# A change to a kernel

A Trainium2 kernel in raw Bass. Each change is traced through the code before it is run; then its result is given, and at the end why.

## The inputs

From the reference program:

~~~python
kernel_name = 'mk_hybrid_d1_jaxref_r8_b96e72'
~~~

The reference program's inputs, by name, type and shape:

~~~text
L0_attn_a_input_data: float32 [16, 256, 128]
L0_attn_a_qk: float32 [128, 128]
L0_attn_a_ov: float32 [128, 128]
L0_attn_b_ln1_g: float32 [128]
L0_attn_b_ln1_b: float32 [128]
L0_attn_b_w_in: float32 [128, 512]
L0_attn_b_w_conv: float32 [256, 4]
L0_attn_b_b_conv: float32 [256]
L0_attn_b_w_xproj: float32 [256, 96]
L0_attn_b_w_dt: float32 [64, 256]
L0_attn_b_b_dt: float32 [256]
L0_attn_b_A_log: float32 [256, 16]
L0_attn_b_Dp: float32 [256]
L0_attn_b_w_out: float32 [256, 128]
L0_attn_b_ln2_g: float32 [128]
L0_attn_b_ln2_b: float32 [128]
L0_attn_b_w_ff1: float32 [128, 512]
L0_attn_b_b_ff1: float32 [512]
L0_attn_b_w_ff2: float32 [512, 128]
L0_attn_b_b_ff2: float32 [128]
L0_ffn_Wg: float32 [128, 8]
L0_ffn_W1: float32 [8, 128, 256]
L0_ffn_W2: float32 [8, 256, 128]
~~~

## The kernel

This version passes the check below. Parts that the changes do not touch are left out, as marked.

~~~python
from contextlib import ExitStack
import concourse.bass as bass
from concourse import mybir
P = 128
ALU = mybir.AluOpType
ACT = mybir.ActivationFunctionType
AX = mybir.AxisListType.X
F32 = mybir.dt.float32
BF16 = mybir.dt.bfloat16
I32 = mybir.dt.int32
EPS = 1e-5
MASKED = -1e30
DIGITS = 15
class Chain:
    def __init__(self, eng, sem):
        self.eng, self.sem = eng, sem
        self.base, self.i, self.per, self.trips, self.k = 0, None, 0, 0, 0
    def loop(self, i, per, trips):
        self.base += self.k
        self.i, self.per, self.trips, self.k = i, per, trips, 0
    def end(self):
        assert self.k == self.per, (self.k, self.per)
        self.base += self.per * self.trips
        self.i, self.k = None, 0
    def step(self, ins):
        ins.then_inc(self.sem, 1)
        self.k += 1
    def wait(self):
        at = self.base + self.k
        self.eng.wait_ge(self.sem, at if self.i is None else self.i * self.per + at)
    def link(self, ins):
        self.step(ins)
        self.wait()
def hybrid_kernel(nc, x_in, qk, ov, ln1_g, ln1_b, w_in, w_conv, b_conv, w_xproj, w_dt, b_dt, A_log, Dp, w_out,
                  ln2_g, ln2_b, w_ff1, b_ff1, w_ff2, b_ff2, Wg, W1, W2, out, normed_rows, routed_out):
    B, S, D = x_in.shape
    T = B * S
    NT = T // P
    E = Wg.shape[1]
# ... lines 40 to 42 left out
    RT = (T + E * (P - 1)) // P
    DI, TAPS = w_conv.shape
    NB = DI // P
    N = A_log.shape[1]
    R = w_dt.shape[0]
    FF = w_ff1.shape[1]
    FFC = FF // P
    G = 512
    NG = T // G
    GT = G // P
# ... lines 53 to 62 stand in the diff
        def sem(name):
            return ctx.enter_context(nc.semaphore(name))
        bank = [ctx.enter_context(nc.psum_tensor(f"bank{k}", [P, 512], F32)) for k in range(4)]
        decay_ps = ctx.enter_context(nc.psum_tensor("decay_ps", [P, 2, NB, G], F32))
        bank += [decay_ps[:, s, b, :] for s in range(2) for b in range(NB)]
        bank = [b[:, :] for b in bank]
        X = sb("X", [P, NT, D])
        r_delta = sb("r_delta", [P, NB, T])
        r_du = sb("r_du", [P, NB, T])
        r_xm = sb("r_xm", [P, NB, T])
        r_zs = sb("r_zs", [P, NB, T])
        delta, du, xm, zs = r_delta, r_du, r_xm, r_zs
# ... lines 75 to 91 left out
        def carve(at, *shape):
            n = 1
            for k in shape:
                n *= k
            names = " ".join("abcd"[:len(shape)])
            v = work[:, at:at + n]
            if len(shape) > 1:
                v = v.rearrange(f"p ({names}) -> p {names}", **dict(zip("abcd", shape)))
            return v
# ... lines 101 to 116 left out
        first = carve(3712, E * NT // 2).bitcast(BF16).rearrange("p (e j) -> p e j", e=E)
# ... lines 118 to 125 left out
        tile_no = carve(3904, NT).bitcast(I32)
        tile_b = carve(3936, NT // 2).bitcast(BF16)
        place_b = carve(3968, NT // 2).bitcast(BF16)
# ... lines 129 to 144 stand in the diff
        ones_b = sb("ones_b", [P, P], BF16)
        not_before_b = sb("not_before_b", [P, P], BF16)
        flag_b = sb("flag_b", [P, E, NT], BF16)
# ... lines 148 to 150 left out
        kk = sb("kk", [P, RT, E])
        source = sb("source", [P, RT], I32)
# ... lines 153 to 159 left out
        base = sb("base", [P, 3])
# ... lines 161 to 183 left out
        rinv = sb("rinv", [P, 2, 2])
        Wg_s = sb("Wg_s", [P, E])
        g1, b1 = sb("g1", [P, 1]), sb("b1", [P, 1])
# ... lines 187 to 193 stand in the diff
        bconv_s = sb("bconv_s", [P, NB])
        wconv_s = sb("wconv_s", [P, TAPS])
        wx_s = sb("wx_s", [P, NB, R + 2 * N])
        wdt_s = sb("wdt_s", [R, DI])
        bdt_s = sb("bdt_s", [P, NB])
        Aneg = sb("Aneg", [P, NB, N])
# ... lines 200 to 216 stand in the diff
        s_attn_w = sem("s_attn_w")
        s_weights = sem("s_weights")
        s_experts = [sem(f"s_experts{n}") for n in range(2)]
# ... lines 220 to 273 left out
        m_x1 = sem("m_x1")
        m_xc = sem("m_xc")
        m_z_ps = sem("m_z_ps")
# ... lines 277 to 297 stand in the diff
        p_out_ps = sem("p_out_ps")
        p_xa = sem("p_xa")
# ... lines 300 to 308 left out
        def col(v, axis=1):
            return v.unsqueeze(axis)
        def over_tiles(v):
            return col(v, 2).broadcast_to([P, E, NT])
        def over_experts(v):
# ... lines 314 to 329 stand in the diff
        def _(sp):
            for q in range(4):
                a, b = q * NT // 4, (q + 1) * NT // 4
                sp.dma_start(X[:, a:b, :], x_tiles[:, a:b, :]).then_inc(s_x[q], 16)
            sp.dma_start(qk_s[:, :], qk).then_inc(s_attn_w, 16)
            sp.dma_start(ov_s[:, :], ov).then_inc(s_attn_w, 16)
            def experts(n):
                sp.dma_start(W1s, W1.rearrange("e d f -> d e f")).then_inc(s_experts[n], 16)
                for c in range(FC):
                    sp.dma_start(W2s[:, :, c, :], W2[:, c * P:(c + 1) * P, :].rearrange("e p d -> p e d")).then_inc(
                        s_experts[n], 16)
            experts(0)
            def ld(dst, src):
                sp.dma_start(dst, src).then_inc(s_weights, 16)
            with nc.allow_non_contiguous_dma(reason="small weights"):
                ld(Wg_s[:, :], Wg)
                for v, w in ((g1, ln1_g), (b1, ln1_b), (g2, ln2_g), (b2, ln2_b)):
                    ld(v[:, :], w.rearrange("(p a) -> p a", a=1))
                ld(win_s[:, :], w_in)
                ld(wconv_row[0:1, :, :], w_conv.rearrange("(a c) k -> a k c", a=1))
                ld(wconv_s[:, :], w_conv[P:2 * P, :])
                ld(bconv_s[:, :], b_conv.rearrange("(b p) -> p b", p=P))
                ld(wx_s[:, :, :], w_xproj.rearrange("(b p) r -> p b r", p=P))
                ld(wdt_s[:, :], w_dt)
                ld(bdt_s[:, :], b_dt.rearrange("(b p) -> p b", p=P))
# ... lines 355 to 363 stand in the diff
                sp.dma_start(normed_rows.rearrange("(j p) d -> p j d", p=P), XN).then_inc(f.kept, 16)
            def routed_tiles(f):
                def store(i):
                    sp.wait_ge(f.y, i + 2)
                    sp.dma_start(rows(routed_out, i), ry).then_inc(f.stored, 16)
                sp.sem_inc(f.stored, 16)
                with sp.Fori(0, RT // 3) as i:
# ... lines 371 to 377 stand in the diff
            for g in range(NG):
                a, b = g * GT, (g + 1) * GT
                sp.wait_ge(ffn[1].added, g + 1)
                sp.dma_start(out_tiles[:, a:b, :], X[:, a:b, :]).then_inc(s_out, 16)
            sp.wait_ge(s_out, 16 * NG)
        @block.gpsimd
        def _(pool):
            ch = Chain(pool, g_chain)
            def slot_tables():
                pool.iota(places, [[1, P], [0, R8]], base=0, channel_multiplier=0,
                          allow_small_or_imprecise_dtypes=True).then_inc(s_tables, 1)
                pool.iota(tiles_k, [[1, RT], [0, R8]], base=0, channel_multiplier=0,
                          allow_small_or_imprecise_dtypes=True).then_inc(s_tables, 1)
            ch.step(pool.memset(ident[:, :], 0.0))
            ch.link(pool.memset(mask[:, :], 0.0))
            ch.step(pool.affine_select(out=ident[:, :], in_=ident[:, :], compare_op=ALU.not_equal, fill=1.0, base=0,
                                       pattern=[[-1, P]], channel_multiplier=1))
# ... lines 395 to 407 stand in the diff
            ch.step(pool.memset(ones_e[:, :], 1.0))
            ch.step(pool.memset(ones_b[:, :], 1.0))
            ch.step(pool.memset(ones_row[:, :], 1.0))
            ch.step(pool.memset(one_c[:, :], 1.0))
            ch.step(pool.iota(em8[:, :, :], [[1, E], [0, NT]], base=-E, channel_multiplier=0,
                              allow_small_or_imprecise_dtypes=True))
            slot_tables()
            ch.step(pool.iota(below[:, :], [[1, 3]], base=-3, channel_multiplier=0,
                              allow_small_or_imprecise_dtypes=True))
            ch.step(pool.iota(tiles_j[:, :], [[1, NT]], base=0, channel_multiplier=0,
# ... lines 418 to 424 left out
            ch.step(pool.affine_select(out=not_before_b[:, :], in_=not_before_b[:, :], compare_op=ALU.is_ge,
                                       fill=0.0, base=0, pattern=[[-1, P]], channel_multiplier=1))
# ... lines 427 to 429 left out
            ch.step(pool.affine_select(out=blocks, in_=blocks, compare_op=ALU.is_ge, fill=0.0, base=0,
                                       pattern=[[-pairs, P // pairs], [0, pairs]], channel_multiplier=1))
            ch.wait()
            ch.step(pool.affine_select(out=blocks, in_=blocks, compare_op=ALU.is_ge, fill=0.0, base=pairs - 1,
# ... lines 434 to 440 stand in the diff
                for i in range(RT // 3):
                    if i > 1:
                        pool.wait_ge(f.x_ps, i - 1)
                    for s in range(3):
                        k = i * 3 + s
                        pool.indirect_dma_start(out=xin[:, i % 2, s, :], out_offset=None, in_=normed_rows,
                                                in_offset=bass.IndirectOffsetOnAxis(ap=source[:, k:k + 1],
                                                                                    axis=0)).then_inc(f.loaded[i % 2], 16)
                pool.wait_ge(f.stored, 16 * (RT // 3 + 1))
                for j in range(NT):
                    pool.indirect_dma_start(out=Y[:, j, :], out_offset=None, in_=routed_out,
                                            in_offset=bass.IndirectOffsetOnAxis(ap=pos[:, j:j + 1],
# ... lines 453 to 477 stand in the diff
                pool.tensor_tensor(xt, xt, xa, ALU.add).then_inc(d_xa, 1)
                apart(pool, d_xa, g * 2 + 1)
                pool.tensor_tensor(xt, xt, col(bff2_s[:, :]).broadcast_to([P, GT, D]), ALU.add).then_inc(d_xa, 1)
            slot_tables()
            routed(ffn[1])
        @block.scalar
        def _(act):
# ... lines 485 to 492 stand in the diff
                    return not isinstance(n, int) or 0 <= n + c + k < B
                if has(-1):
                    act.wait_ge(a_pT_ps, n + c)
                    A(pT_a[:, 1 - s], bank[7 - s][:, 0:384], ACT.Copy).then_inc(a_pT, 1)
                if has(0):
                    act.wait_ge(a_max, (n * 2) + (2 * c + 2))
                    A(pr_a[:, s, 0:P], sc_a[:, s, 0:P], ACT.Exp, scale=-1.0, bias=nmax[:, s, 0:1],
                      accum_out=psum_e[:, s, 0:1])
                    A(pr_a[:, s, P:P + S], sc_a[:, s, P:P + S], ACT.Exp, scale=-1.0, bias=nmax[:, s, 1:2],
                      accum_out=psum_e[:, s, 1:2]).then_inc(a_exp, 1)
                if has(1):
                    act.wait_ge(a_uv_ps, n + (c + 2))
                    A(uv_a[:, 1 - s, 0:S], bank[3 - s][:, 0:S], ACT.Copy).then_inc(a_uv, 1)
# ... lines 506 to 513 left out
            def normed_tokens(f):
                for g in range(NG):
# ... lines 516 to 518 left out
                    A(xsT[:, g % 2], bank[g % 4], ACT.Copy).then_inc(f.turn.xT, 1)
            def route_ffn(f):
                act.wait_ge(f.shifted, 1)
                A(pe, pe, ACT.Exp).then_inc(f.exps, 1)
                act.wait_ge(f.hot_tile, 1)
                A(tile_ids[:, 0], hot_tile, ACT.Copy, scale=rows_p[:, 0:1]).then_inc(f.tile_ids, 1)
                act.preload_act_table(ACT.Gelu)
                def tiles(i):
                    for s in range(3):
                        act.wait_ge(f.h_ps, i * 3 + (s + 1))
                        A(rhT[:, s], bank[s][:, 0:F], ACT.Gelu).then_inc(f.h, 1)
# ... lines 530 to 533 left out
            act.wait_ge(s_weights, 16 * (N_WEIGHTS - 1))
# ... lines 535 to 537 left out
            def second_block(g):
                act.wait_ge(m_conv, g + 1)
                A(xm[:, 1, g * G:(g + 1) * G], conv_sum[:, g % 2], ACT.Silu, bias=bconv_s[:, 1:2]).then_inc(m_x1, 1)
            for g in range(NG):
                at = slice(g * G, (g + 1) * G)
                act.wait_ge(m_xc_ps, g + 1)
                A(xm[:, 0, at], bank[2], ACT.Silu, bias=bconv_s[:, 0:1]).then_inc(m_xc, 1)
                if g > 1:
                    act.wait_ge(m_x1, g - 1)
                act.wait_ge(m_x1_ps, g + 1)
                A(conv_sum[:, g % 2], bank[X1_BANK[g % 2]], ACT.Copy, scale=wconv_s[:, PAD:TAPS]).then_inc(m_taps, 1)
# ... lines 549 to 556 left out
            act.sem_inc(m_delta, 2)
            with act.Fori(0, NG // 2) as i:
                ch.loop(i, 2 * (NB + 1), NG // 2)
                for s in range(2):
                    apart(act, m_delta, i * 2 + (s + 1))
                    act.wait_ge(m_raw_ps, i * 2 + (s + 1))
                    for b in range(NB):
                        ch.step(A(ln_part[s][:, b], bank[4 + 2 * s + b], ACT.Abs, bias=bdt_s[:, b:b + 1]))
                    for b in range(NB):
                        last = A(pos_part[s][:, b], bank[4 + 2 * s + b], ACT.Relu, bias=bdt_s[:, b:b + 1])
                    last.then_inc(m_raw, 1)
                    ch.wait()
# ... lines 569 to 591 stand in the diff
                        j = i * (2 * GT) + (s * GT + q)
                        last = A(XA[:, bass.ds(j, 1), :], X[:, bass.ds(j, 1), :], ACT.Identity,
                                 scale=rs[:, bass.ds(j, 1)], bias=nmr[:, bass.ds(j, 1)])
# ... lines 595 to 597 left out
            def hidden(g):
                for c in range(FFC):
                    act.wait_ge(d_h_ps, g * FFC + (c + 1))
                    A(hT[:, c], bank[2 + c], ACT.Gelu_apprx_tanh, bias=bff1_s[:, c:c + 1]).then_inc(d_h, 1)
            def normed_group(g):
                act.wait_ge(f.logits, g + 1)
                act.wait_ge(f.turn.ps, g + 2)
                A(xsT[:, 1], bank[6], ACT.Copy).then_inc(f.turn.xT, 1)
            act.sem_inc(f.logits, 1)
# ... lines 607 to 613 left out
        def _(dve):
# ... lines 615 to 651 left out
            def attend(n, c=0):
# ... lines 653 to 662 left out
                if has(2):
                    dve.wait_ge(a_xT_ps, n + (c + 3))
                    V.tensor_copy(xT_a[:, s], bank[s][:, 0:S]).then_inc(a_xT, 1)
# ... lines 666 to 700 left out
            def route_ffn(f, n):
# ... lines 702 to 704 left out
                V.tensor_tensor(pe, logits, over_experts(tl), ALU.subtract).then_inc(f.shifted, 1)
# ... lines 706 to 708 left out
                V.tensor_tensor(prob, pe, over_experts(tl), ALU.mult).then_inc(f.to_turn, 1)
# ... lines 710 to 746 left out
                V.tensor_tensor(thr_row.bitcast(I32), low[:, 0:1].broadcast_to([P, P]),
                                high[:, :].broadcast_to([P, P]), ALU.bitwise_or).then_inc(f.to_turn, 1)
# ... lines 749 to 802 left out
                V.tensor_tensor(tile_ids[:, 1], hot_tile, each(tiles_j[:, :]), ALU.mult).then_inc(f.tile_ids, 1)
# ... lines 804 to 809 left out
                V.tensor_tensor(source[:, :], ktab[:, :], bank[2][:, 0:RT], ALU.add).then_inc(f.source, 1)
# ... lines 811 to 816 left out
                V.scalar_tensor_tensor(out=etab[:, :], in0=three[:, :, 1], scalar=float(E), in1=three[:, :, 0],
                                       op0=ALU.mult, op1=ALU.add).then_inc(f.routed, 1)
# ... lines 819 to 846 left out
            dve.wait_ge(s_weights, 16 * (N_WEIGHTS - 1))
            dve.wait_ge(s_conv_ps, 1)
            V.tensor_tensor(wfold[:, :, 0:P], col(win_s[:, 0:P]).broadcast_to([P, TAPS, P]),
                            bank[6].rearrange("p (k c) -> p k c", k=TAPS), ALU.mult).then_inc(s_prepared, 1)
            for b in range(NB):
                V.tensor_scalar(diagD[:, b, :], ident[:, :], Dp_s[:, b:b + 1], None, ALU.mult).then_inc(
# ... lines 853 to 865 left out
            def turned_group(g):
                dve.wait_ge(m_turn.ps, g + 1)
                V.tensor_scalar(xaT[:, g * GB:(g + 1) * GB, PAD:SP_], bank[0].rearrange("p (q t) -> p q t", q=GB),
                                g1[:, 0:1], b1[:, 0:1], ALU.mult, ALU.add).then_inc(m_turn.xT, 1)
# ... lines 870 to 895 left out
                normed_group(g + 1)
                later_taps(g - 1)
# ... lines 898 to 970 stand in the diff
                    dve.wait_ge(p_xl, i * 2 + (s + 1))
                    dve.wait_ge(p_out_ps, i * 2 + (s + 1))
                    xa = XA[:, bass.ds(i * (2 * GT) + s * GT, GT), :]
                    V.tensor_tensor(xa, xa, bank[s].rearrange("p (q d) -> p q d", q=GT), ALU.add).then_inc(p_xa, 1)
                    apart(dve, p_xa, i * 2 + (s + 3))
                    for q in range(GT):
                        ch.step(tile_stats(XA, i * (2 * GT) + (s * GT + q)))
            ch.end()
# ... lines 979 to 984 left out
            def turned_group(g):
                dve.wait_ge(d_turn.ps, g + 1)
                V.tensor_scalar(xsT[:, 0], bank[0], g2[:, 0:1], b2[:, 0:1], ALU.mult, ALU.add).then_inc(
                    d_turn.xT, 1)
            f = ffn[1]
            def dense_out(g, more):
# ... lines 991 to 1002 left out
                dve.sem_inc(s_passed, 1)
# ... lines 1004 to 1017 left out
            for g in range(NG):
                gathered_group(ffn[1], g)
                dve.sem_inc(ffn[1].added, 1)
        @block.tensor
        def _(pe_):
            mm, tr = nc.tensor.matmul, nc.tensor.transpose
            pe_.wait_ge(s_first_const, 1)
            pe_.wait_ge(s_attn_w, 32)
            pe_.sem_inc(a_fin, 2)
# ... lines 1027 to 1069 left out
            pe_.wait_ge(s_weights, 16 * (N_WEIGHTS - 1))
# ... lines 1071 to 1091 left out
            def route_ffn(f, n):
# ... lines 1093 to 1097 left out
                for k in range(DIGITS):
                    pe_.wait_ge(f.flags, k + 1)
                    mm(bank[3][:, 0:3], same_expert[:, :], n_reached[:, :], start=True, stop=True).then_inc(
                        f.counts, 1)
                pe_.wait_ge(f.to_turn, 2)
                tr(bank[4][:, 0:P], thr_row, ident[:, :]).then_inc(f.turned, 1)
# ... lines 1104 to 1106 left out
                mm(bank[0][:, 0:E * NT], not_before_b[:, :], flags, start=True, stop=False).then_inc(f.counts, 1)
                pe_.wait_ge(f.flags, DIGITS + 2)
                mm(bank[0][:, 0:E * NT], ones_b[:, :], over_tiles(cnt_b[:, :]), start=False, stop=True).then_inc(
# ... lines 1110 to 1112 left out
                mm(bank[0][:, 0:E * NT], not_before_b[:, :], flags, start=True, stop=True).then_inc(f.counts, 1)
# ... lines 1114 to 1123 left out
                pe_.sem_inc(f.y, 1)
# ... lines 1125 to 1154 left out
                pe_.wait_ge(f.y, RT // 3 + 1)
# ... lines 1156 to 1161 left out
            pe_.wait_ge(s_prepared, 1 + NB)
# ... lines 1163 to 1167 left out
            pe_.sem_inc(m_xc, 1)
            pe_.sem_inc(m_z, 1)
            def in_proj(g):
# ... lines 1171 to 1180 left out
                mm(bank[X1_BANK[g % 2]], win_s[:, P:2 * P], xaT[:, seqs, PAD:SP_], start=True,
                   stop=True).then_inc(m_x1_ps, 1)
                pe_.wait_ge(m_z, g + 1)
                for b in range(NB):
                    last = mm(bank[4 + b], win_s[:, DI + b * P:DI + (b + 1) * P], xaT[:, seqs, PAD:SP_],
                              start=True, stop=True)
                last.then_inc(m_z_ps, 1)
            turned_group(m_turn, 0)
            for g in range(NG):
# ... lines 1190 to 1266 stand in the diff
                for s in range(2):
                    pe_.wait_ge(p_yg, i * 2 + (s + 1))
                    for q in range(GT):
                        for b in range(NB):
                            last = mm(bank[s][:, q * P:(q + 1) * P], ygs[:, s, b, q * P:(q + 1) * P], wout_s[:, b, :],
                                      start=(b == 0), stop=(b == NB - 1))
                    last.then_inc(p_out_ps, 1)
            pe_.sem_inc(d_x, 1)
            def dense(g, more, behind):
# ... lines 1276 to 1284 left out
                for q in range(GT):
                    for c in range(FFC):
                        if q == 0:
                            pe_.wait_ge(d_h, g * FFC + (c + 1))
# ... lines 1289 to 1293 left out
            def normed_group(g):
                pe_.wait_ge(ffn[1].turn.xs, g + 1)
                for q in range(GT):
                    last = tr(bank[6][:, q * P:(q + 1) * P], XN[:, g * GT + q, :], ident[:, :])
                last.then_inc(ffn[1].turn.ps, 1)
            def logits(g):
                pe_.wait_ge(ffn[1].turn.xT, g + 1)
                for q in range(GT):
# ... lines 1302 to 1307 stand in the diff
            for g in range(2, NG - 1):
                dense(g, True, 2)
# ... lines 1310 to 1339 left out
~~~

## The check

Each version is built for the chip and then run in the instruction-level simulator with its race detector on. The run must end, and the outputs must be finite and agree with the reference within bounds. A version can fail by a data race, a semaphore race, a deadlock, NaN or inf, wrong values, a read of memory that it has not written, or a refusal by the build. The simulator fills memory that was never written with NaN and refuses most reads of bytes that still belong to an earlier tile.

## Change 1, to the kernel above

~~~diff
--- before.py
+++ after.py
@@ -53,10 +53,10 @@
     GB = G // S
     PAD = TAPS - 1
     SP_ = S + PAD
-    BC3 = 3 * 2 * N
+    PR = R + 2 * N
     R8 = 8
     LOW = 6
-    assert NT * E == 256 and RT % 6 == 3 and BC3 == 96 and S == 2 * P
+    assert NT * E == 256 and RT % 6 == 3 and FF == 2 * DI and TAPS == GT and S == 2 * P
     with ExitStack() as ctx:
         def sb(name, shape, dt=F32):
             return ctx.enter_context(nc.sbuf_tensor(name, shape, dt))
@@ -129,16 +129,12 @@
         W1x = carve(0, 3, F)
         rhT = carve(768, 3, F)
         ry = carve(1536, 3, P)
-        dtT = carve(0, 2, G)
-        bcr = carve(1024, 1, G)
-        bc_hi = carve(1536, G // 2).bitcast(BF16)[R:R + 2 * N]
-        bc_lo = carve(1792, G // 2).bitcast(BF16)[R:R + 2 * N]
+        proj = carve(0, 2, G)
         pos_part = [carve(4096, NB, G), carve(2048, NB, G)]
         ln_part = [carve(5120, NB, G), carve(3072, NB, G)]
         xaT = carve(2048, B, SP_)
         h = carve(0, 4, NB, G)
-        dBu1 = carve(4096, NB, G)
-        C_bc = carve(5120, 2, G)
+        decay = carve(4096, 2, NB, G)
         hT = carve(2048, FFC, G)
         ygs = carve(2048, 2, NB, G)
         ident = sb("ident", [P, P])
@@ -187,7 +183,12 @@
         g2, b2 = sb("g2", [P, 1]), sb("b2", [P, 1])
         win_s = sb("win_s", [P, 2 * DI])
         wfold = sb("wfold", [P, TAPS, DI])
-        dBu = [wfold[:, :, :].rearrange("p k c -> p (k c)").rearrange("p (b t) -> p b t", b=NB), dBu1]
+        dBuT1 = sb("dBuT1", [P, GT, DI])
+        dBuT = [wfold, dBuT1]
+        duT = sb("duT", [P, 2, GT - 1, DI])
+        C_bc2 = sb("C_bc2", [P, 2, G])
+        C_bc = [C_bc2[:, 0], C_bc2[:, 1], win_s[:, :]]
+        B_T = sb("B_T", [P, NT, N])
         tables = wfold[:, :, :].rearrange("p k c -> p (k c)")
         places = tables[:, 0:P * R8 // 2].bitcast(BF16).rearrange("p (s r) -> p s r", r=R8)
         tiles_k = tables[:, P * R8 // 2:(P + RT) * R8 // 2].bitcast(BF16).rearrange("p (k r) -> p k r", r=R8)
@@ -200,17 +201,16 @@
         Dp_s = sb("Dp_s", [P, NB])
         diagD = sb("diagD", [P, NB, P])
         wout_s = sb("wout_s", [P, NB, D])
-        wff1_s = sb("wff1_s", [P, FF])
+        wff = sb("wff", [P, 2, FF])
+        wff1_s = wff[:, 0]
+        wff2_s = wff[:, 1].rearrange("p (c d) -> p c d", c=FFC)
+        yT = wff[:, :, :].rearrange("p a (k d) -> p (a k) d", d=DI)
         bff1_s = sb("bff1_s", [P, FFC])
-        wff2_s = sb("wff2_s", [P, FFC, D])
         bff2_s = sb("bff2_s", [P, D])
         ones_row = sb("ones_row", [1, P])
-        pick = sb("pick", [BC3, 2 * N, P], BF16)
-        pick_one = sb("pick_one", [BC3, 2 * N], BF16)
-        bc_parts = sb("bc_parts", [BC3, T], BF16)
         s_first_const = sem("s_first_const")
         s_const = sem("s_const")
-        s_pick = sem("s_pick")
+        s_ff = sem("s_ff")
         s_tables = sem("s_tables")
         s_passed = sem("s_passed")
         s_x = [sem(f"s_x{q}") for q in range(4)]
@@ -277,21 +277,27 @@
         m_z = sem("m_z")
         m_dt_ps = sem("m_dt_ps")
         m_dt = sem("m_dt")
-        m_bc_read = sem("m_bc_read")
-        m_bc = sem("m_bc")
+        m_bt_ps = sem("m_bt_ps")
+        m_bt = sem("m_bt")
+        s_c_rows = [sem(f"s_c_rows{s}") for s in range(2)]
         m_raw_ps = sem("m_raw_ps")
         m_raw = sem("m_raw")
         m_soft = sem("m_soft")
         m_delta = sem("m_delta")
         m_du = sem("m_du")
-        c_B = sem("c_B")
-        c_C = sem("c_C")
+        c_zero = sem("c_zero")
+        c_uT_ps = sem("c_uT_ps")
+        c_uT = sem("c_uT")
+        c_scaled = sem("c_scaled")
+        c_scaled_last = sem("c_scaled_last")
         c_dBu = sem("c_dBu")
         c_decay = sem("c_decay")
         c_h = sem("c_h")
-        c_C_sb = sem("c_C_sb")
+        s_C = [sem(f"s_C{k}") for k in range(3)]
         c_hC = sem("c_hC")
         c_y = sem("c_y")
+        c_yT = sem("c_yT")
+        c_yd = sem("c_yd")
         c_gated = sem("c_gated")
         p_yg = sem("p_yg")
         p_xl = sem("p_xl")
@@ -314,16 +320,23 @@
             return col(v, 1).broadcast_to([P, E, NT])
         def by_tile(v):
             return v.rearrange("p e j -> p j e")
-        def tokens_of(g, n):
-            return bass.ds(g * G + n // N * G, G)
+        c_rows = routed_out[0:N * T // D, :].rearrange("(n a) d -> n (a d)", n=N)
+        STEPS = NG * N
+        def tokens_of(g):
+            return slice(g * G, (g + 1) * G)
         def rows(routed, i):
             return routed[bass.ds(i * (3 * P), 3 * P), :].rearrange("(k p) d -> p k d", p=P)
         def apart(eng, semaphore, value):
             eng.wait_ge(semaphore, value)
             eng.sem_inc(s_passed, 1)
         block = ctx.enter_context(nc.Block())
-        N_WEIGHTS = 20
+        N_WEIGHTS = 18
         X1_BANK = (3, 1)
+        SUM_LAG = 3
+        DU_TURNS = (9, 11, 13, 15)
+        Y_LAG = 2
+        Y_TURNS = (4, 6)
+        GATES = (4, 6)
         FIRST = 1
         ATT_LOOP = (B - 4) // 2
         @block.sync
@@ -355,9 +368,7 @@
                 ld(Aneg[:, :, :], A_log.rearrange("(b p) n -> p b n", p=P))
                 ld(Dp_s[:, :], Dp.rearrange("(b p) -> p b", p=P))
                 ld(wout_s[:, :, :], w_out.rearrange("(b p) d -> p b d", p=P))
-                ld(wff1_s[:, :], w_ff1)
                 ld(bff1_s[:, :], b_ff1.rearrange("(c p) -> p c", p=P))
-                ld(wff2_s[:, :, :], w_ff2.rearrange("(c p) d -> p c d", p=P))
                 ld(bff2_s[:, :], b_ff2.rearrange("(a d) -> a d", a=1).broadcast_to([P, D]))
             def keep_normed(f):
                 sp.wait_ge(f.turn.xs, NG)
@@ -371,7 +382,19 @@
                     store(i)
             keep_normed(ffn[0])
             routed_tiles(ffn[0])
-            sp.wait_ge(c_gated, NG + 1)
+            for g in range(NG):
+                sp.wait_ge(m_dt, g + 1)
+                sp.dma_start(c_rows[:, tokens_of(g)], proj[R + N:PR, g % 2]).then_inc(s_c_rows[g % 2], 16)
+            for s in range(2):
+                sp.wait_ge(s_c_rows[s], 16 * NG // 2)
+            for m in range(STEPS):
+                g, n = m // N, m % N
+                if m > 2:
+                    sp.wait_ge(c_hC, m - 2)
+                sp.dma_start(C_bc[m % 3], c_rows[n:n + 1, tokens_of(g)].broadcast_to([P, G])).then_inc(s_C[m % 3], 16)
+            sp.wait_ge(c_yd, 2 * NG)
+            sp.dma_start(wff1_s, w_ff1).then_inc(s_ff, 16)
+            sp.dma_start(wff2_s, w_ff2.rearrange("(c p) d -> p c d", p=P)).then_inc(s_ff, 16)
             experts(1)
             keep_normed(ffn[1])
             routed_tiles(ffn[1])
@@ -395,13 +418,6 @@
             ch.link(pool.affine_select(out=mask[:, P:S], in_=mask[:, P:S], compare_op=ALU.is_ge, fill=MASKED, base=0,
                                        pattern=[[-1, P]], channel_multiplier=1))
             pool.sem_inc(s_first_const, 1)
-            ch.link(pool.memset(pick_one[:, :], 0.0))
-            for part in range(3):
-                last = pool.affine_select(out=pick_one[:, :], in_=pick_one[:, :], compare_op=ALU.not_equal, fill=1.0,
-                                          base=-2 * N * part, pattern=[[-1, 2 * N]], channel_multiplier=1)
-                if part < 2:
-                    ch.link(last)
-            last.then_inc(s_pick, 1)
             ch.step(pool.memset(not_before_b[:, :], -1.0))
             ch.step(pool.memset(resets[:, :, :], 1.0))
             ch.step(pool.memset(padded[:, :], 0))
@@ -434,7 +450,6 @@
                                        pattern=[[pairs, P // pairs], [0, pairs]], channel_multiplier=-1))
             ch.wait()
             pool.sem_inc(s_const, 1)
-            pool.sem_inc(c_hC, 2)
             def routed(f):
                 pool.wait_ge(f.source, 1)
                 pool.wait_ge(f.kept, 16)
@@ -453,25 +468,11 @@
                                                                                 axis=0)).then_inc(
                                                 f.gathered[j // GT], 16)
             routed(ffn[0])
-            def softplus(i, s, last):
-                at = bass.ds(i * (2 * G) + s * G, G)
-                pool.wait_ge(m_soft, i * 2 + (s + 1))
-                pool.tensor_tensor(delta[:, :, at], pos_part[s], ln_part[s], ALU.add).then_inc(m_delta, 1)
-                if not last:
-                    pool.wait_ge(m_delta, i * 2 + (s + 3))
-                    pool.tensor_tensor(du[:, :, at], delta[:, :, at], xm[:, :, at], ALU.mult).then_inc(m_du, 1)
-            with pool.Fori(0, NG // 2 - 1) as i:
-                for s in range(2):
-                    softplus(i, s, False)
-            for s in range(2):
-                softplus(NG // 2 - 1, s, True)
-            with pool.Fori(0, NG) as g:
-                for n in range(N):
-                    s = n % 2
-                    pool.wait_ge(c_h, g * N + (n + 3))
-                    pool.wait_ge(c_C_sb, g * N + (n + 1))
-                    pool.tensor_tensor(h[:, n % 4], h[:, n % 4], col(C_bc[:, s]).broadcast_to([P, NB, G]),
-                                       ALU.mult).then_inc(c_hC, 1)
+            for m in range(STEPS):
+                pool.wait_ge(c_h, m + 1)
+                pool.wait_ge(s_C[m % 3], 16 * (m // 3 + 1))
+                pool.tensor_tensor(h[:, m % 4], h[:, m % 4], col(C_bc[m % 3]).broadcast_to([P, NB, G]),
+                                   ALU.mult).then_inc(c_hC, 1)
             pool.wait_ge(p_xa, NG + 2)
             with pool.Fori(0, NG) as g:
                 xt, xa = X[:, bass.ds(g * GT, GT), :], XA[:, bass.ds(g * GT, GT), :]
@@ -485,8 +486,6 @@
             ch = Chain(act, a_chain)
             A = nc.scalar.activation
             act.preload_act_table(ACT.Exp)
-            act.wait_ge(s_pick, 1)
-            A(pick[:, :, :], col(pick_one[:, :], 2).broadcast_to([BC3, 2 * N, P]), ACT.Copy).then_inc(s_pick, 1)
             def attend(n, c=0):
                 s = (n + c) % 2 if isinstance(n, int) else c % 2
                 def has(k):
@@ -569,23 +568,50 @@
                     ch.link(A(ln_part[s], ln_part[s], ACT.Exp, scale=-1.0))
                     A(ln_part[s], ln_part[s], ACT.Ln, bias=one_c[:, 0:1]).then_inc(m_soft, 1)
             ch.end()
-            act.wait_ge(m_delta, NG + 1)
-            with act.Fori(0, NG) as g:
-                for n in range(N):
-                    s = n % 2
-                    apart(act, c_h, g * N + (n + 1))
-                    for b in range(NB):
-                        d = delta[:, b, bass.ds(g * G, G)].rearrange("p (q t) -> p q t", q=GB)[:, :, 1:S]
-                        o = decay_ps[:, s, b, :].rearrange("p (q t) -> p q t", q=GB)[:, :, 1:S]
-                        last = A(o, d, ACT.Exp, scale=Aneg[:, b, n:n + 1])
-                    last.then_inc(c_decay, 1)
-                    act.wait_ge(c_C, g * N + (n + 1))
-                    act.wait_ge(c_hC, g * N + (n + 1))
-                    A(C_bc[:, s], bank[3], ACT.Copy).then_inc(c_C_sb, 1)
+            act.wait_ge(m_bt, NG)
+            act.wait_ge(m_delta, NG + 2)
+            def turned_du(g, k):
+                act.wait_ge(c_uT_ps, g * GT + (k + 1))
+                A(duT[:, g % 2, k], bank[3][:, 0:DI], ACT.Copy).then_inc(c_uT, 1)
+            def turned_y(g):
+                act.wait_ge(c_y, (g + 1) * N)
+                if g > 0:
+                    act.wait_ge(c_yd, NB * g)
+                A(yT[:, 0:2], bank[0].rearrange("p (k d) -> p k d", k=2), ACT.Copy)
+                A(yT[:, 2:4], bank[1].rearrange("p (k d) -> p k d", k=2), ACT.Copy).then_inc(c_yT, 1)
+            def scaled(m):
+                g, n = m // N, m % N
+                if m > 1:
+                    act.wait_ge(c_dBu, m - 1)
+                if n == 0:
+                    act.wait_ge(c_uT, (g + 1) * (GT - 1))
+                for k in range(GT - 1):
+                    last = A(dBuT[m % 2][:, k, :], duT[:, g % 2, k], ACT.Copy, scale=B_T[:, g * GT + k, n:n + 1])
+                last.then_inc(c_scaled, 1)
+            for k in range(GT - 1):
+                turned_du(0, k)
+            scaled(0)
+            act.wait_ge(c_zero, 1)
+            for m in range(STEPS):
+                g, n = m // N, m % N
+                if m > 1:
+                    act.wait_ge(c_h, m - 1)
+                for b in range(NB):
+                    d = delta[:, b, tokens_of(g)].rearrange("p (q t) -> p q t", q=GB)[:, :, 1:S]
+                    o = decay[:, m % 2, b, :].rearrange("p (q t) -> p q t", q=GB)[:, :, 1:S]
+                    last = A(o, d, ACT.Exp, scale=Aneg[:, b, n:n + 1])
+                last.then_inc(c_decay, 1)
+                if m + 1 < STEPS:
+                    scaled(m + 1)
+                if g + 1 < NG and n in DU_TURNS[0:GT - 1]:
+                    turned_du(g + 1, DU_TURNS.index(n))
+                if g > 0 and n == Y_LAG:
+                    turned_y(g - 1)
+            turned_y(NG - 1)
             with act.Fori(0, NG // 2) as i:
                 for s in range(2):
                     if s == 0:
-                        act.wait_ge(c_gated, NG + 1)
+                        act.wait_ge(c_gated, NB * NG)
                     apart(act, p_xa, i * 2 + (s + 1))
                     A(ygs[:, s], xm[:, :, bass.ds(i * (2 * G) + s * G, G)], ACT.Copy).then_inc(p_yg, 1)
                     for q in range(GT):
@@ -898,73 +924,61 @@
             turned_group(NG - 1)
             later_taps(NG - 2)
             later_taps(NG - 1)
-            def inner(i, s):
-                dve.wait_ge(m_dt_ps, i * 2 + (s + 1))
-                V.tensor_copy(dtT[0:R, s], bank[s][0:R, :]).then_inc(m_dt, 1)
-                at = bass.ds(i * (2 * G) + s * G, G)
-                bc, rest = bank[s][R:R + 2 * N, :], bcr[R:R + 2 * N, 0]
-                ch.link(V.tensor_copy(bc_hi[:, :], bc))
-                ch.step(V.tensor_copy(bc_parts[0:2 * N, at], bc_hi[:, :]))
-                V.tensor_tensor(rest, bc, bc_hi[:, :], ALU.subtract).then_inc(m_bc_read, 1)
-                dve.wait_ge(m_bc_read, i * 2 + (s + 3))
-                ch.link(V.tensor_copy(bc_lo[:, :], rest))
-                ch.step(V.tensor_copy(bc_parts[2 * N:4 * N, at], bc_lo[:, :]))
-                V.tensor_tensor(bc_parts[4 * N:6 * N, at], rest, bc_lo[:, :], ALU.subtract).then_inc(m_bc, 1)
-                dve.wait_ge(m_bc, i * 2 + (s + 1))
-            def delta_x(g):
-                at = bass.ds(g * G, G)
+            def projected(g):
+                dve.wait_ge(m_dt_ps, g + 1)
+                if g > 1:
+                    dve.wait_ge(m_raw_ps, g - 1)
+                    dve.wait_ge(m_bt_ps, g - 1)
+                    dve.wait_ge(s_c_rows[g % 2], 16 * (g // 2))
+                V.tensor_copy(proj[0:PR, g % 2], bank[g % 2][0:PR, :]).then_inc(m_dt, 1)
+            def soft(g):
+                at = tokens_of(g)
+                dve.wait_ge(m_bt_ps, g + 1)
+                V.tensor_copy(B_T[:, g * GT:(g + 1) * GT, :],
+                              bank[2 + g % 2][:, 0:GT * PR].rearrange("p (q r) -> p q r", r=PR)[:, :, R:R + N]).then_inc(
+                                  m_bt, 1)
+                dve.wait_ge(m_soft, g + 1)
+                V.tensor_tensor(delta[:, :, at], pos_part[g % 2], ln_part[g % 2], ALU.add).then_inc(m_delta, 1)
                 dve.wait_ge(m_delta, g + 3)
                 V.tensor_tensor(du[:, :, at], delta[:, :, at], xm[:, :, at], ALU.mult).then_inc(m_du, 1)
-            with dve.Fori(0, NG // 2) as i:
-                ch.loop(i, 2 * 4, NG // 2)
-                for s in range(2):
-                    inner(i, s)
-            ch.end()
-            dve.wait_ge(m_raw, NG + 2)
-            V.memset(decay_ps[:, :, :, 0:G:S], 0.0).then_inc(c_h, 1)
-            dve.wait_ge(c_h, 1)
-            dve.sem_inc(c_h, 1)
-            dve.sem_inc(c_dBu, 1)
-            dve.sem_inc(c_gated, 1)
-            def times_B(g, n):
-                m = g * N + n
-                dve.wait_ge(c_h, m + 1)
-                dve.wait_ge(c_B, m + 1)
-                V.tensor_tensor(dBu[n % 2], du[:, :, tokens_of(g, n)], col(bank[2]).broadcast_to([P, NB, G]),
-                                ALU.mult).then_inc(c_dBu, 1)
-            def scan(g, n):
-                m = g * N + n
-                dve.wait_ge(c_dBu, m + 2)
+            for g in range(NG):
+                projected(g)
+                if g > 0:
+                    soft(g - 1)
+            soft(NG - 1)
+            V.memset(decay[:, :, :, 0:G:S], 0.0).then_inc(c_zero, 1)
+            for s in range(2):
+                dve.wait_ge(s_c_rows[s], 16 * NG // 2)
+            def scaled_last(m):
+                g, n = m // N, m % N
+                if n == 0:
+                    dve.wait_ge(c_uT_ps, (g + 1) * GT)
+                V.tensor_scalar(dBuT[m % 2][:, GT - 1, :], bank[2][:, 0:DI],
+                                B_T[:, g * GT + GT - 1, n:n + 1], None, ALU.mult).then_inc(c_scaled_last, 1)
+            def scan(m):
+                dve.wait_ge(c_dBu, m + 1)
                 dve.wait_ge(c_decay, m + 1)
-                dve.wait_ge(c_y, m + 1)
-                V.tensor_tensor_scan(h[:, n % 4].rearrange("p b t -> p (b t)"),
-                                     decay_ps[:, n % 2].rearrange("p b t -> p (b t)"),
-                                     dBu[n % 2].rearrange("p b t -> p (b t)"), 0.0, ALU.mult, ALU.add).then_inc(c_h, 1)
-            def gated(g):
-                dve.wait_ge(c_y, g * N + (N + 4))
-                at = tokens_of(g, 0)
-                for b in range(NB):
-                    last = V.tensor_tensor(xm[:, b, at], bank[b], zs[:, b, at], ALU.mult)
-                last.then_inc(c_gated, 1)
-            dve.wait_ge(m_du, NG - 2)
-            times_B(0, 0)
-            delta_x(NG - 2)
-            for n in range(2):
-                times_B(0, n + 1)
-                scan(0, n)
-                if n == 0:
-                    delta_x(NG - 1)
-            dve.wait_ge(m_du, NG)
-            with dve.Fori(0, NG - 1) as g:
-                for n in range(2, N + 2):
-                    times_B(g, n + 1)
-                    scan(g, n)
-                gated(g)
-            for n in range(2, N):
-                if n + 1 < N:
-                    times_B(NG - 1, n + 1)
-                scan(NG - 1, n)
-            gated(NG - 1)
+                if m > 3:
+                    dve.wait_ge(c_y, m - 3)
+                V.tensor_tensor_scan(h[:, m % 4].rearrange("p b t -> p (b t)"),
+                                     decay[:, m % 2].rearrange("p b t -> p (b t)"),
+                                     decay_ps[:, m % 2].rearrange("p b t -> p (b t)"), 0.0, ALU.mult,
+                                     ALU.add).then_inc(c_h, 1)
+            def gated(g, b):
+                dve.wait_ge(c_yd, NB * g + (b + 1))
+                V.tensor_tensor(xm[:, b, tokens_of(g)], bank[3], zs[:, b, tokens_of(g)], ALU.mult).then_inc(c_gated, 1)
+            dve.wait_ge(m_bt, NG)
+            for m in range(2):
+                scaled_last(m)
+            for m in range(STEPS):
+                g, n = m // N, m % N
+                scan(m)
+                if m + 2 < STEPS:
+                    scaled_last(m + 2)
+                if g > 0 and n in GATES:
+                    gated(g - 1, GATES.index(n))
+            for b in range(NB):
+                gated(NG - 1, b)
             with dve.Fori(0, NG // 2) as i:
                 ch.loop(i, 2 * GT, NG // 2)
                 for s in range(2):
@@ -1190,77 +1204,97 @@
                 in_proj(g)
             pe_.wait_ge(m_xc, NG + 1)
             pe_.wait_ge(m_conv, NG)
-            pe_.sem_inc(m_bc_read, 2)
             pe_.sem_inc(m_raw, 2)
-            def project(i, s):
-                at = bass.ds(i * (2 * G) + s * G, G)
-                pe_.wait_ge(m_x1, i * 2 + (s + 1))
-                pe_.wait_ge(m_bc_read, i * 2 + (s + 1))
+            def project(g):
+                pe_.wait_ge(m_x1, g + 1)
+                if g > 1:
+                    pe_.wait_ge(m_dt, g - 1)
                 for b in range(NB):
-                    last = mm(bank[s][0:R + 2 * N, :], wx_s[:, b, :], xm[:, b, at], start=(b == 0),
+                    last = mm(bank[g % 2][0:PR, :], wx_s[:, b, :], xm[:, b, tokens_of(g)], start=(b == 0),
                               stop=(b == NB - 1))
                 last.then_inc(m_dt_ps, 1)
-            def to_raw(i, s):
+            def to_raw(g):
                 pe_.wait_ge(m_z, NG + 1)
-                pe_.wait_ge(m_dt, i * 2 + (s + 1))
-                pe_.wait_ge(m_raw, i * 2 + (s + 1))
+                pe_.wait_ge(m_dt, g + 1)
+                pe_.wait_ge(m_raw, g + 1)
                 for b in range(NB):
-                    last = mm(bank[4 + 2 * s + b], wdt_s[:, b * P:(b + 1) * P], dtT[0:R, s], start=True, stop=True)
+                    last = mm(bank[4 + g % 2 * 2 + b], wdt_s[:, b * P:(b + 1) * P], proj[0:R, g % 2], start=True,
+                              stop=True)
                 last.then_inc(m_raw_ps, 1)
-            def projections(i, more):
-                project(i, 1)
-                to_raw(i, 0)
-                if more:
-                    project(i + 1, 0)
-                to_raw(i, 1)
-            project(0, 0)
-            with pe_.Fori(0, NG // 2 - 1) as i:
-                projections(i, True)
-            projections(NG // 2 - 1, False)
-            pe_.wait_ge(s_pick, 2)
-            pe_.wait_ge(m_bc, NG)
-            pe_.wait_ge(m_bc_read, NG + 2)
-            pe_.sem_inc(c_y, 4)
-            def pick_B(g, n):
-                pe_.wait_ge(c_dBu, g * N + (n + 1))
-                mm(bank[2], pick[:, n % N, :], bc_parts[:, tokens_of(g, n)], start=True, stop=True).then_inc(c_B, 1)
-            def pick_C(g, n):
-                if n > 0:
-                    pe_.wait_ge(c_C_sb, g * N + n)
-                mm(bank[3], pick[:, N + n % N, :], bc_parts[:, tokens_of(g, n)], start=True, stop=True).then_inc(
-                    c_C, 1)
-            def start_sum(g):
-                pe_.wait_ge(c_gated, g + 1)
+            def turned_bc(g):
+                if g > 1:
+                    pe_.wait_ge(m_bt, g - 1)
+                for k in range(GT):
+                    last = tr(bank[2 + g % 2][:, k * PR:(k + 1) * PR], proj[0:PR, g % 2, k * P:(k + 1) * P],
+                              ident[0:PR, 0:PR])
+                last.then_inc(m_bt_ps, 1)
+            project(0)
+            for g in range(NG):
+                if g + 1 < NG:
+                    project(g + 1)
+                to_raw(g)
+                turned_bc(g)
+            pe_.wait_ge(m_bt, NG)
+            pe_.wait_ge(m_raw, NG + 2)
+            def turned_du(g, k):
+                pe_.wait_ge(m_du, g + 1)
+                if k == GT - 1:
+                    pe_.wait_ge(c_scaled_last, g * N)
+                elif k > 0:
+                    pe_.wait_ge(c_uT, g * (GT - 1) + k)
+                elif g > 1:
+                    pe_.wait_ge(c_gated, NB * (g - 1))
                 for b in range(NB):
-                    mm(bank[b], diagD[:, b, :], xm[:, b, tokens_of(g, 0)], start=True, stop=False)
-            def sum_state(g, n):
-                pe_.wait_ge(c_hC, g * N + (n + 3))
-                for b in range(NB):
-                    last = mm(bank[b], ident[:, :], h[:, n % 4, b, :], start=False, stop=(n == N - 1))
+                    last = tr(bank[2 if k == GT - 1 else 3][:, b * P:(b + 1) * P],
+                              du[:, b, g * G + k * P:g * G + (k + 1) * P], ident[:, :])
+                last.then_inc(c_uT_ps, 1)
+            def turned_dBu(m):
+                pe_.wait_ge(c_scaled, m + 1)
+                pe_.wait_ge(c_scaled_last, m + 1)
+                if m > 1:
+                    pe_.wait_ge(c_h, m - 1)
+                for k in range(GT):
+                    for b in range(NB):
+                        last = tr(decay_ps[:, m % 2, b, k * P:(k + 1) * P], dBuT[m % 2][:, k, b * P:(b + 1) * P],
+                                  ident[:, :])
+                last.then_inc(c_dBu, 1)
+            def summed(m):
+                g, n = m // N, m % N
+                pe_.wait_ge(c_hC, m + 1)
+                if n == 0 and g > 0:
+                    pe_.wait_ge(c_yT, g)
+                for k in range(GT):
+                    for b in range(NB):
+                        at = k % 2 * DI + b * P
+                        last = mm(bank[k // 2][:, at:at + P], h[:, m % 4, b, k * P:(k + 1) * P], ident[:, :],
+                                  start=(n == 0 and at == 0), stop=(n == N - 1), is_transpose=True,
+                                  skip_group_check=True)
                 last.then_inc(c_y, 1)
-            LATE = N // 2 + 2
-            def states(g, n, picked):
-                if n == 2:
-                    start_sum(g)
-                first = 2 <= n < LATE
-                if not first and n >= 2:
-                    sum_state(g, n - 2)
-                if n + 2 < picked:
-                    pick_B(g, n + 2)
-                if n + 1 < picked:
-                    pick_C(g, n + 1)
-                if first:
-                    sum_state(g, n - 2)
-            pick_B(0, 0)
-            pick_C(0, 0)
-            pick_B(0, 1)
-            for n in range(2):
-                states(0, n, N)
-            with pe_.Fori(0, NG - 1) as g:
-                for n in range(2, N + 2):
-                    states(g, n, 2 * N)
-            for n in range(2, N + 2):
-                states(NG - 1, n, N)
+            def y_of(g, b):
+                pe_.wait_ge(c_yT, g + 1)
+                if b == 0:
+                    pe_.wait_ge(c_uT, (GT - 1) * min(g + 2, NG))
+                else:
+                    pe_.wait_ge(c_gated, NB * g + b)
+                mm(bank[3], diagD[:, b, :], xm[:, b, tokens_of(g)], start=True, stop=False, skip_group_check=True)
+                for k in range(GT):
+                    last = mm(bank[3][:, k * P:(k + 1) * P], yT[:, k, b * P:(b + 1) * P], ident[:, :], start=False,
+                              stop=True, is_transpose=True, skip_group_check=True)
+                last.then_inc(c_yd, 1)
+            for k in range(GT):
+                turned_du(0, k)
+            for m in range(STEPS + SUM_LAG):
+                g, n = m // N, m % N
+                if m < STEPS:
+                    turned_dBu(m)
+                if g + 1 < NG and n in DU_TURNS:
+                    turned_du(g + 1, DU_TURNS.index(n))
+                if m >= SUM_LAG:
+                    summed(m - SUM_LAG)
+                if 0 < g < NG and n in Y_TURNS:
+                    y_of(g - 1, Y_TURNS.index(n))
+            for b in range(NB):
+                y_of(NG - 1, b)
             for s in range(2):
                 pe_.sem_inc(p_xa, 1)
             with pe_.Fori(0, NG // 2) as i:
@@ -1302,6 +1336,7 @@
                     last = logits_of(g * GT + q, xsT[:, 1, q * P:(q + 1) * P])
                 last.then_inc(ffn[1].logits, 1)
             pe_.sem_inc(ffn[1].turn.ps, 1)
+            pe_.wait_ge(s_ff, 32)
             turned_group(d_turn, 0)
             dense(0, True, 0)
             dense(1, True, 1)
~~~

### Trace

1. The diff, hunk by hunk.
- Constants: BC3 gives way to PR; the assert gains FF == 2*DI and TAPS == GT.
- Work carves: `proj` at 0, `decay` at 4096.
- SBUF: dBuT1, duT, C_bc2, B_T added; win_s becomes a third C_bc slot.
- `wff` holds both FF weights and is aliased by yT; pick tensors go.
- Semaphores: m_bt*, c_uT*, c_scaled*, s_C, s_c_rows, c_yT, c_yd, s_ff.
- c_rows is a view of routed_out. N_WEIGHTS becomes 18.
- SP: two weight loads move, C rows go through DRAM, and the wait before experts(1) changes.
- Pool: softplus goes; the C multiply is unrolled.
- ACT: turned_du, turned_y, scaled, decay.
- DVE: projected, soft, scaled_last, scan, gated.
- PE: project, to_raw, turned_bc, turned_du, turned_dBu, summed, y_of, and the s_ff wait.

2. Sizes. The old 3*2*N == 96 gives N=16. NT*E == 256 with RT%6 == 3 fits E=8, NT=32, T=4096, NG=8, RT=39. Then G=512, GT=4, NB=2, DI=256, PR=96 with R=64, STEPS=128. SBUF adds 4+6+4+2 = 16 KiB and drops pick (8 KiB), bc_parts (8 KiB) and pick_one: no growth. `decay` ends at 6144, where old C_bc ended.

3. Weight count. Printed `ld` calls left: Wg, four norm vectors, win, two wconv, bconv, wx, wdt, bdt, Aneg, Dp, wout, bff1, bff2 = 17. Waits are for 16*(18-1). It matches.

4. Projection phase. project(g) reuses bank g%2 after `m_dt, g - 1`, so projected(g-2) has read it. projected(g) overwrites proj[g%2] after m_raw_ps and m_bt_ps reach g-1 and s_c_rows[g%2] reaches 16*(g//2). For g=2 that is 1, 1, 16, and for g=7 it is 6, 6, 48: exactly the readers of g-2. The row DMA for g waits m_dt g+1, which follows that wait, so one semaphore never has two DMAs in flight. turned_bc uses banks 2 and 3; their ACT readers finished by m_xc NG+1 and, through the taps, m_conv NG. PE's project(1) runs before to_raw(0), and DVE's projected(1) before soft(0): no cycle.

5. m_delta: does `dve.wait_ge(m_delta, g + 3)` count right? ACT adds 2, DVE one per group, so g=0 needs 3 and g=7 needs 10. ACT's wait NG+2 = 10 agrees. The memset of decay columns follows soft(6) and soft(7), whose waits cover the reads and writes of pos_part[0] and ln_part[0].

6. DRAM aliasing. c_rows covers 512 rows of routed_out. Could ffn[0]'s gathers still read them? The first row DMA waits m_dt 1, which follows mamba inputs built from the gathered X; the consuming DVE lines for ffn[0] are left out, but that data dependence runs through them. Before reading back, SP waits both s_c_rows at 64, which is every row. ffn[1]'s stores follow all scans.

7. C slots. DMA m waits c_hC m-2, so multiply m-3 is finished with slot m%3. m=3 waits 1; m=127 waits 125. Pool waits 16*(m//3+1): 16 for m=0, 688 for m=127 on slot 1. win_s as slot 2 is first written after all m_dt, hence after every in_proj matmul, since PE matmuls complete in program order.

8. Bank 3. Order is turned_du k=0..2, then y_of b=0,1. turned_du(1,0), at m=9, has no explicit wait on the copy of turned_du(0,2). Is this open? turned_dBu already waited c_scaled, and ACT's scaled(0) waits c_uT 3: closed. For g=2, k=0 waits c_gated 2, both gates of group 0. y_of(0,0), at m=20, waits c_uT 6, all copies through group 1; y_of(0,1) waits c_gated 1. At the end y_of(7,0) waits c_yT 8 and c_uT 24, without naming gated(6,1). turned_y(7) needs c_y 128, which needs c_hC 128 and scan(127), queued on DVE after gated(6,1). The DVE queue is strict FIFO, so that read is over.

9. Bank 2. turned_du(g,3) waits c_scaled_last g*16. At m=15 PE needs 16; DVE issued scaled_last(15) after scan(13). Then scaled_last(16), queued after scan(14), waits c_uT_ps 8, which PE supplies at m=15 without needing scan(14). No cycle.

10. Scan pipeline. turned_dBu(m) waits c_h m-1, so scan(m-2) has left banks 4+2*(m%2) and its partner. ACT decay(m) has the same wait on its slot. scaled(m+1) waits c_dBu m, so turned_dBu(m-1) has read that dBuT. scaled_last(m+2) follows scan(m), which waited c_dBu m+1. Scan m≥4 waits c_y m-3, and summed(m-4) is issued at PE step m-1, before turned_dBu(m). duT[g%2] is rewritten by ACT two groups on, after its wait for c_uT_ps, which PE raises there only behind its c_scaled waits. The scan takes one PSUM input (decay_ps) and one from SBUF.

11. Sums. summed(m) for n=0 sets start only at `at == 0`, once per bank; the other three blocks in bank 0 or 1 find cleared columns and overwrite, then all add until n=15. Does an fp32 transpose accumulate? The Trainium skill's PSUM page says a 1- or 2-byte transpose never accumulates, and that an fp32 one did set the written bit; its "never adds" is limited to the narrow forms. All operands here are F32. y_of's first matmul starts the whole bank and four transposes add onto it. The layouts agree: channel-token, token-channel, and back.

12. turned_y(0) runs on ACT at m=18, needing c_y 16, whose summed(15) is at PE step 18; PE needs only scaled(18), issued at ACT step 17. summed(16), at PE step 19, waits c_yT 1. y_of follows at 20 and 22, gated on DVE at the same turns. The tail, m=128..130, drains summed(125..127). No cycle.

13. After the loop. yT's last PE read is c_yd 16, which SP waits before loading wff; PE waits s_ff 32 before dense. ygs overlaps h[2] and h[3] but waits c_gated 16. experts(1) now waits c_yd 16 rather than all gates; gated(7,1) may still read zs and write xm. Whether W1s or W2s share r_zs is in lines left out, so no clash is shown.

14. Weighing. No printed access is unordered and no wait is unreachable. Riskiest is bank 3 shared by turned_du and y_of, closed by `act.wait_ge(c_uT, (g + 1) * (GT - 1))`, `c_gated` and `c_uT ... min(g + 2, NG)`. Residual doubts are the accumulating fp32 transposes and the unseen home of W1s. The expected result is a pass.

Verdict before the run: it passes the check (chance of passing: 72 in 100).

### Result

The version passed the check. It also gave the right result on a Trainium2 chip.

## Why change 1 passed

A near version failed with a semaphore race:

~~~text
SemaphoreRace: DVE (I-3893) waits for semaphore $215 s_c_rows >= 16, which can be met by SP (I-99) (incremented it to 16) and also by SP (I-101) (incremented it to 32): on hardware the wait may pass after either.
~~~

From that version to this one (the hunks that bear on the fault; 5 others are left out):

~~~diff
--- before.py
+++ after.py
@@ -280,5 +280,5 @@
         m_bt_ps = sem("m_bt_ps")
         m_bt = sem("m_bt")
-        s_c_rows = sem("s_c_rows")
+        s_c_rows = [sem(f"s_c_rows{s}") for s in range(2)]
         m_raw_ps = sem("m_raw_ps")
         m_raw = sem("m_raw")
@@ -385,6 +385,7 @@
             for g in range(NG):
                 sp.wait_ge(m_dt, g + 1)
-                sp.dma_start(c_rows[:, tokens_of(g)], proj[R + N:PR, g % 2]).then_inc(s_c_rows, 16)
-            sp.wait_ge(s_c_rows, 16 * NG)
+                sp.dma_start(c_rows[:, tokens_of(g)], proj[R + N:PR, g % 2]).then_inc(s_c_rows[g % 2], 16)
+            for s in range(2):
+                sp.wait_ge(s_c_rows[s], 16 * NG // 2)
             for m in range(STEPS):
                 g, n = m // N, m % N
@@ -929,5 +930,5 @@
                     dve.wait_ge(m_raw_ps, g - 1)
                     dve.wait_ge(m_bt_ps, g - 1)
-                    dve.wait_ge(s_c_rows, 16 * (g - 1))
+                    dve.wait_ge(s_c_rows[g % 2], 16 * (g // 2))
                 V.tensor_copy(proj[0:PR, g % 2], bank[g % 2][0:PR, :]).then_inc(m_dt, 1)
             def soft(g):
@@ -947,10 +948,11 @@
             soft(NG - 1)
             V.memset(decay[:, :, :, 0:G:S], 0.0).then_inc(c_zero, 1)
-            dve.wait_ge(s_c_rows, 16 * NG)
+            for s in range(2):
+                dve.wait_ge(s_c_rows[s], 16 * NG // 2)
             def scaled_last(m):
                 g, n = m // N, m % N
                 if n == 0:
                     dve.wait_ge(c_uT_ps, (g + 1) * GT)
-                V.tensor_scalar(dBuT[m % 2][:, GT - 1, :], bank[2][:, g % 2 * DI:(g % 2 + 1) * DI],
+                V.tensor_scalar(dBuT[m % 2][:, GT - 1, :], bank[2][:, 0:DI],
                                 B_T[:, g * GT + GT - 1, n:n + 1], None, ALU.mult).then_inc(c_scaled_last, 1)
             def scan(m):
~~~

The likeliest break was the reuse of `proj`. `projected(g)` overwrites `proj[:, g % 2]`, which SP's row DMA of group g-2 may still be reading unless a wait orders the two.

In the near version every row DMA incremented one `s_c_rows`, and DVE waited `16 * (g - 1)`. At g=2 that is 16, the value in the message. By then `m_dt` can be 2, so row DMAs 0 and 1 may both be in flight, likely I-99 and I-101. The message says either can meet the wait. The Trainium skill's DMA page says why that matters: a DMA's engines finish independently, so two DMAs sharing a semaphore can fill the count before the first has landed.

Here `s_c_rows[g % 2]` splits them. DVE waits `16 * (g // 2)`, 16 at g=2, which only row DMA 0 can supply: row DMA 2 waits `m_dt` 3, which `projected(2)` raises after that wait. At g=7 the 48 comes from DMAs 1, 3 and 5. The final waits are 64 per parity.

The rule, that where a wait takes less than the total each increment it does not count must be ordered after the wait or after the increments it counts, fits the message and that page. The `bank[2]` slice in `scaled_last` also differs, and 5 hunks are not printed; no run shows the near version's fate with the semaphore alone split (not run).

The trace in hindsight. The forecast was right. Step 4 decided it: it recounts the waits (1, 1, 16 at g=2; 6, 6, 48 at g=7) and concludes "one semaphore never has two DMAs in flight", the very point on which the near version failed. Step 14 ranked bank 3 as the riskiest place instead.

Steps 4 (bank 2 and 3 readers), 6 (ffn[0] gathers) and 13 (home of W1s) rest partly on left-out lines. The pass shows no race the simulator reports there, and the chip gave the right result. Step 11's doubt about accumulating fp32 transposes is settled for this kernel by the right result on the chip.

To carry over. When several DMAs increment one semaphore and a wait takes a value below the total, check that each increment the wait does not count is ordered after that wait or after the increments it counts; splitting by buffer slot achieves this where the slot's reuse is itself gated.
